# A change to a kernel

A Trainium2 kernel in raw Bass. Each change is traced through the code before it is run; then its result is given, and at the end why.

## The inputs

The reference program's inputs, by name, type and shape:

~~~text
L0_attn_x: float32 [4, 512, 256]
L0_attn_Wqkv: float32 [256, 768]
L0_attn_bqkv: float32 [768]
L0_attn_Wout: float32 [256, 256]
L0_attn_bout: float32 [256]
L0_ffn_gate_w: float32 [8, 256]
L0_ffn_gate_b: float32 [8]
L0_ffn_w1: float32 [8, 512, 256]
L0_ffn_b1: float32 [8, 512]
L0_ffn_w2: float32 [8, 256, 256]
L0_ffn_b2: float32 [8, 256]
L1_attn_Wq: float32 [256, 256]
L1_attn_bq: float32 [256]
L1_attn_Wk: float32 [128, 256]
L1_attn_bk: float32 [128]
L1_attn_Wv: float32 [128, 256]
L1_attn_bv: float32 [128]
L1_attn_Wo: float32 [256, 256]
L1_attn_bo: float32 [256]
L1_attn_rand_matrix: float32 [8, 16]
L1_ffn_W1: float32 [1024, 256]
L1_ffn_W2: float32 [256, 1024]
L1_ffn_W3: float32 [1024, 256]
~~~

## The kernel

This version passes the check below. Parts that the changes do not touch are left out, as marked.

~~~python
from contextlib import ExitStack
import numpy as np
import concourse.bass as bass
from concourse import mybir
ALU = mybir.AluOpType
ACT = mybir.ActivationFunctionType
F32 = mybir.dt.float32
F32R = mybir.dt.float32r
F16 = mybir.dt.float16
U32 = mybir.dt.uint32
I32 = mybir.dt.int32
AX_X = mybir.AxisListType.X
P = 128
BATCH, SEQ, D = 4, 512, 256
TOKENS = BATCH * SEQ
TILES = TOKENS // P
BATCH_P = P // BATCH
BT = SEQ // P
KC = D // P
EPS = 1e-5
E, I = 8, 256
# ... lines 22 to 24 left out
H, HD = 16, 16
# ... lines 26 to 28 left out
SK = 64
NB = 2 * -(-((2 * TOKENS + E * (P - 1)) // P) // 2)
LIVE = (2 * TOKENS + E * (P - 1)) // P
PAIRS = -(-LIVE // 2)
# ... lines 33 to 38 stand in the diff
REC = REC_W1 + REC_W2 + 2 * IC
EARLY = E // 2 + 1
def f32(ap):
    return ap.bitcast(F32)
# ... lines 43 to 48 left out
class Semaphores:
# ... lines 50 to 53 left out
    def __call__(self, name):
        self.held.append(self.nc.alloc_semaphore(name=f"{self.tag}_{name}"))
# ... lines 56 to 61 left out
class Norm:
    def __init__(self, nc, sem, g, tag, slots, rows=None):
        self.nc, self.g, self.slots, self.rows = nc, g, slots, rows
        s = lambda n: sem(f"{tag}_{n}")
# ... lines 66 to 70 left out
        self.turned = s("turned")
        self.hi_done = s("hi_done")
        self.lo_done = s("lo_done")
# ... lines 74 to 113 left out
    def rstd(self, pool, b):
# ... lines 115 to 140 left out
    def normalise(self, dve, b, x_block):
        nc, g, q = self.nc, self.g, self.slot(b)
        dve.wait_ge(self.rstd_done, b + 1)
        if not isinstance(b, int) or b >= self.slots:
            dve.wait_ge(self.turned, b - self.slots + 1)
# ... lines 146 to 149 left out
    def turn(self, pe, b, banks, taken=None):
        nc, g, q = self.nc, self.g, self.slot(b)
        pe.wait_ge(self.xn_done, b + 1)
        if not isinstance(b, int) or b >= self.slots:
            pe.wait_ge(taken or self.lo_done, b - self.slots + 1)
        for k in range(KC):
            for i in range(BT):
                last = nc.tensor.transpose(g.ps[:, banks + k, i * P:(i + 1) * P],
                                           self.xn()[:, q, i, k * P:(k + 1) * P], g.ident[:, :])
        last.then_inc(self.turned, 1)
    def high(self, act, b, banks, xt_hi):
        act.wait_ge(self.turned, b + 1)
        self.nc.scalar.activation(xt_hi, self.g.ps[:, banks:banks + KC, :], ACT.Copy) \
            .then_inc(self.hi_done, 1)
    def low(self, dve, b, banks, xt_hi, xt_lo):
        dve.wait_ge(self.hi_done, b + 1)
        self.nc.vector.tensor_tensor(xt_lo, self.g.ps[:, banks:banks + KC, :], f32(xt_hi),
                                     ALU.subtract).then_inc(self.lo_done, 1)
class Choice:
    def __init__(self, nc, sem, g, norm, xt_of, banks):
        self.nc, self.g, self.norm, self.xt_of, self.banks = nc, g, norm, xt_of, banks
# ... lines 171 to 174 left out
    def out_of_turn(self, act, b, banks):
        self.norm.high(act, b, banks, self.xt_of(b))
    def logits_of(self, pe, b, bank):
        nc, g = self.nc, self.g
        pe.wait_ge(self.norm.hi_done, b + 1)
        if b >= self.banks:
            pe.wait_ge(self.logits_added, b - self.banks + 1)
# ... lines 182 to 188 stand in the diff
        mine = slice(b * BT, (b + 1) * BT)
        dve.wait_ge(self.logits_ready, b + 1)
        nc.vector.tensor_tensor(g.logits[:, mine, :],
                                g.ps[:, bank, 0:BT * E].rearrange("p (t e) -> p t e", e=E),
                                g.gate_b[:, :].unsqueeze(1).to_broadcast([P, BT, E]), ALU.add) \
            .then_inc(self.logits_added, 1)
        dve.wait_ge(self.logits_added, b + 1)
        for t in range(b * BT, (b + 1) * BT):
            last = nc.vector.max(g.top[:, t, :], g.logits[:, t, :])
        last.then_inc(self.top_done, 1)
        dve.wait_ge(self.top_done, b + 1)
        for t in range(b * BT, (b + 1) * BT):
            last = nc.vector.max_index(g.top_at[:, t, :], g.top[:, t, :], g.logits[:, t, :])
        last.then_inc(self.at_done, 1)
def program(nc, ins, out):
    with ExitStack() as ctx:
        sb = lambda n, shape, dt=F32: ctx.enter_context(nc.sbuf_tensor(n, shape, dt))
        sem = lambda n: ctx.enter_context(nc.semaphore(n))
        g = Shared()
        g.ps = ctx.enter_context(nc.psum_tensor("ps", [P, 8, 512], F32))
        g.x = sb("x", [P, TILES, D])
        g.turned_dram = [nc.dram_tensor(f"x_turned{n}", (TOKENS, D), F32, kind="Internal").ap() for n in range(2)]
        g.ident = sb("ident", [P, P])
# ... lines 212 to 216 left out
        g.rstd = sb("rstd", [P, BATCH, BT])
        g.ones = sb("ones", [P, P], F32R)
# ... lines 219 to 221 left out
        g.blocks = sb("blocks", [P, NB])
        g.token = sb("token", [P, 2 * TILES], F16)
        g.spare = sb("spare", [P, NB])
        g.stand_in = sb("stand_in", [P, NB])
# ... lines 226 to 232 stand in the diff
        g.top = sb("top", [P, TILES, 8])
        g.top_at = sb("top_at", [P, TILES, 8], U32)
        g.low_dram = nc.dram_tensor("low_weights", (E // 2, P, REC_W1 + REC_W2), F32, kind="Internal").ap()
        g.route_dram = nc.dram_tensor("route_rows", (2 * TILES, P), F32, kind="Internal").ap()
# ... lines 237 to 240 left out
        g.back = nc.alloc_sbuf_tensor_at("back", [P, BATCH, 2, BT, D], F32, offset=nc.sbuf_base + 2 * 3 * D * 4)
        g.back_here = [sem(f"back_here{b}") for b in range(BATCH)]
        g.back_half = sem("back_half")
        g.w_early = nc.alloc_sbuf_tensor_at("w_early", [P, E, REC_W1 + REC_W2], F32R,
                                            offset=nc.sbuf_base + E * (REC_W1 + REC_W2) * 4)
# ... lines 246 to 254 left out
        one = KC * HID * 4
# ... lines 256 to 279 left out
        f.norm = Norm(nc, sem, g, "fea_norm", 2)
# ... lines 281 to 295 left out
def spin(nc, g, bank, count):
    for _ in range(count):
        nc.tensor.matmul(g.ps[:, bank, 0:P], g.ident[:, :], g.column[:, :], start=True, stop=True)
def x_of(g):
    return lambda b: (lambda i: g.x[:, b * BT + i, :])
class Region:
    def __init__(self, nc, ctx, name, size):
        self.nc, self.name = nc, name
        self.base = self.at = nc.sbuf_base
        self.end = self.base + size
        ctx.enter_context(nc.sbuf_tensor(name, [P, size // 4], F32))
    def __call__(self, name, shape, dt=F32):
        tensor = self.nc.alloc_sbuf_tensor_at(f"{self.name}_{name}", shape, dt, offset=self.at)
        self.at += -(-(2 if dt == F16 else 4) * int(np.prod(shape[1:])) // 32) * 32
        assert self.at <= self.end, (self.name, name, self.at - self.end)
# ... lines 311 to 317 stand in the diff
    exact = dict(allow_small_or_imprecise_dtypes=True)
    nc.gpsimd.iota(g.column[:, :], [[1, P]], base=0, channel_multiplier=0, **exact)
    nc.gpsimd.iota(g.blocks[:, :], [[P, NB]], base=0, channel_multiplier=0, **exact)
    nc.gpsimd.iota(g.token[:, :], [[-TOKENS - 1, 2], [P, TILES]], base=1, channel_multiplier=1, **exact)
    nc.gpsimd.iota(g.spare[:, :], [[P, NB]], base=REAL + 1, channel_multiplier=1, **exact)
    nc.gpsimd.iota(g.row[:, :], [[0, 1]], base=0, channel_multiplier=1, **exact)
    nc.gpsimd.iota(g.stand_in[:, :], [[0, NB]], base=1, channel_multiplier=1, **exact)
    nc.gpsimd.iota(g.ahead[:, :], [[1, P]], base=0, channel_multiplier=-1, **exact).then_inc(done, 1)
    pool.wait_ge(done, 1)
    nc.gpsimd.tensor_scalar(g.strict[:, :], g.ahead[:, :], 0.0, None, ALU.is_gt)
    nc.gpsimd.tensor_scalar(g.minus_low[:, :], g.row[:, :], float(LO_ROW), -1.0, ALU.is_ge, ALU.mult).then_inc(done, 1)
    pool.wait_ge(done, 2)
    nc.gpsimd.tensor_scalar(g.row_e[:, :], g.minus_low[:, :], float(LO_ROW), None, ALU.mult).then_inc(done, 1)
    pool.wait_ge(done, 3)
    nc.gpsimd.tensor_tensor(g.row_e[:, :], g.row_e[:, :], g.row[:, :], ALU.add).then_inc(done, 1)
# ... lines 333 to 339 left out
        last = nc.vector.scalar_tensor_tensor(out=g.x[:, t, :], in0=f.back[:, b % 3, r, i, :],
                                              scalar=g.route[:, r, t:t + 1], in1=g.x[:, t, :],
                                              op0=ALU.mult, op1=ALU.add)
    last.then_inc(f.combined, 1)
def experts_stage(nc, g, ins, which, x_dram, f):
    with ExitStack() as ctx:
        tag = f"moe{which}"
        sb = lambda n, shape, dt=F32: ctx.enter_context(nc.sbuf_tensor(f"{tag}_{n}", shape, dt))
        sem = Semaphores(nc, ctx, tag)
# ... lines 349 to 351 left out
        if which == 0:
# ... lines 353 to 355 left out
            offset = sb("offset", [P, TILES, E])
# ... lines 357 to 361 left out
        top_atf = sb("top_atf", [P, TILES, 2])
# ... lines 363 to 366 left out
        pos = sb("pos", [P, 2, 2 * TILES])
# ... lines 368 to 382 left out
        if which == 0:
            by_gate = units("by_gate", [P, 2, SEQ])
# ... lines 385 to 408 left out
        pick = narrow("pick", [P, 2, TILES, E])
# ... lines 410 to 412 left out
        spot = narrow("spot", [P, 2, TILES, E])
# ... lines 414 to 422 left out
        if which == 0:
            consts, small_here, xn_stored, pool_const = sem("consts"), sem("small_here"), sem("xn_stored"), sem("pool_const")
# ... lines 425 to 442 left out
        routed, margin_done, route_done, chosen_done = (
            sem("routed"), sem("margin_done"), sem("route_done"), sem("chosen_done"))
# ... lines 445 to 448 left out
        scattered = [sem(f"scattered{s}") for s in range(2)]
        x_turned, xhi_done, xlo_done, h_ready = sem("x_turned"), sem("xhi_done"), sem("xlo_done"), sem("h_ready")
        sig_done, gate_done, y_done, y_turned = sem("sig_done"), sem("gate_done"), sem("y_done"), sem("y_turned")
# ... lines 452 to 461 stand in the diff
        if which == 0:
            jobs = split(g.wqkv, "wqkv") + split(g.wout, "wout")
        else:
            jobs = [(flat(had_r[:, :, :]), later[:, 0:2 * P], flat(ins["had"]))]
            for at in (slice(0, HC // 2), slice(HC // 2, HC)):
                jobs.append((flat(part[0][:, at, :]), flat(part[1][:, at, :]), flat(ins["w2"][:, at, :])))
# ... lines 468 to 472 left out
        h_part = lambda j, half: g.ps[:, 2 * (j % 2):2 * (j % 2) + size(j), :].rearrange(
            "p i (c h f) -> p i c h f", c=IC, h=2)[:, :, :, half, :]
# ... lines 475 to 482 left out
        def _(sp):
            if which == 0:
                for b in range(BATCH):
                    sp.dma_start(g.x[:, b * BT:(b + 1) * BT, :], x_dram[:, b * BT:(b + 1) * BT, :]) \
# ... lines 487 to 493 stand in the diff
            def stored_low(e):
                sp.dma_start(f32(w[1][:, e, :]), g.low_dram[e - E // 2]).then_inc(low_here[e - E // 2], 16)
            def biases():
# ... lines 497 to 501 left out
            if which == 0:
                sp.dma_start(g.gate_b[:, :], ins["gate_b"].rearrange("(a e) -> a e", a=1).partition_broadcast(P)) \
                    .then_inc(small_here, 16)
                sp.dma_start(g.iota[:, :], ins["iota"]).then_inc(small_here, 16)
# ... lines 506 to 526 left out
            for j, (hi, _, source) in enumerate(jobs):
# ... lines 528 to 536 left out
                if which == 1 and j == 1:
                    for b in range(BATCH):
                        mine = slice(b * BT, (b + 1) * BT)
                        sp.dma_start(g.x[:, mine, :], by_sixteens(g.turned_dram[0])[:, mine, :]).then_inc(x_here[b], 16)
# ... lines 541 to 546 left out
            if which == 0:
                for half, here in ((0, g.back_half), (1, g.back_here[0])):
                    tiles = slice(2 * half, 2 * half + 2)
# ... lines 550 to 552 left out
            for b in range(BATCH if which == 1 else 0):
                if b >= 3:
                    sp.wait_ge(f.combined, 2 * (b - 2))
                for r in range(2):
                    rows = g.made_dram[r * TOKENS:(r + 1) * TOKENS, :]
                    mine = by_sixteens(rows)[:, b * BT:(b + 1) * BT, :]
                    sp.dma_start(f.back[:, b % 3, r, :, :], mine).then_inc(f.back_here[b % 3], 16)
# ... lines 560 to 566 stand in the diff
            def offsets(b):
                if b == 0:
                    pool.wait_ge(sums_out, 1)
                    pool.wait_ge(small_here, 32)
                pool.wait_ge(shift_done, b + 1)
                mine = offset[:, b * BT:(b + 1) * BT, :]
                nc.gpsimd.tensor_tensor(mine, gate_sums[:, :].unsqueeze(1).to_broadcast([P, BT, E]),
                                        shift[:, b, :].unsqueeze(2).to_broadcast([P, BT, E]), ALU.mult) \
                    .then_inc(offset_done, 1)
                pool.wait_ge(offset_done, 2 * b + 1)
                nc.gpsimd.tensor_tensor(mine, mine, g.gate_b[:, :].unsqueeze(1).to_broadcast([P, BT, E]), ALU.add) \
                    .then_inc(offset_done, 1)
# ... lines 579 to 592 left out
            at = lambda q, n: bass.IndirectOffsetOnAxis(ap=index[:, q, n:n + 1], axis=0)
            def gather(j):
                if j >= AHEAD:
                    pool.wait_ge(x_turned, j - AHEAD + 1)
                for i in range(size(j)):
                    nc.gpsimd.indirect_dma_start(out=xs[:, j % AHEAD, i, :], out_offset=None, in_=g.xn_dram[:, :],
                                                 in_offset=at(0, 2 * j + i)).then_inc(gathered[j % AHEAD], 16)
# ... lines 600 to 612 left out
            if which == 1:
                f.first_norm.rstd(pool, 0)
        @block.tensor
        def _(pe):
            def turn_biases():
                pe.wait_ge(b1_filled, 1)
                for q in range(2 * IC):
                    last = nc.tensor.transpose(Y_BANK[:, q * P:(q + 1) * P], b1_src[:, q, :], g.ident[:, :])
                last.then_inc(b1_turned, 1)
            if which == 0:
                def turn_rows(b):
                    pe.wait_ge(x_here[b], 16)
                    if b >= 2:
                        pe.wait_ge(rows_copied, b - 1)
                    for k in range(KC):
                        for i in range(BT):
                            last = nc.tensor.transpose(g.ps[:, 4 + 2 * (b % 2) + k, i * P:(i + 1) * P],
                                                       g.x[:, b * BT + i, k * P:(k + 1) * P], g.ident[:, :])
                    last.then_inc(rows_turned, 1)
# ... lines 632 to 638 stand in the diff
                    pe.wait_ge(rows_copied, b + 1)
# ... lines 640 to 664 stand in the diff
                turn_rows(3)
                gates(2)
                turn_gates(1)
                gates(3)
# ... lines 669 to 673 left out
            nc.tensor.matmul(g.ps[:, 2, 0:TILES * E], g.ones[:, :], by_expert, start=True, stop=True)
            nc.tensor.matmul(g.ps[:, 3, 0:TILES * E], g.strict[:, :], by_expert, start=True, stop=True) \
                .then_inc(ranked, 1)
            spin(nc, g, 4, 13)
            pe.wait_ge(routed, 16)
            spin(nc, g, 4, 13)
# ... lines 680 to 688 left out
            if which == 1:
                pe.wait_ge(route_done, 2)
                nc.tensor.transpose(g.ps[0:2 * TILES, 7, 0:P], route[:, :, :].rearrange("p r t -> p (r t)"),
                                    g.ident[:, :]).then_inc(route_turned, 1)
# ... lines 693 to 722 left out
            def first(j, mine=None, between=None):
                mine = mine or [expert(2 * j + i) for i in range(size(j))]
# ... lines 725 to 749 left out
            def second(j, mine=None):
                mine = mine or [expert(2 * j + i) for i in range(size(j))]
# ... lines 752 to 805 left out
        def _(act):
            def high(e):
                act.wait_ge(rec_here[e], 16)
                raw = w[1 if e < E - LOADED else 0]
                nc.scalar.activation(w[0][:, e, :], f32(raw[:, e, :]), ACT.Copy).then_inc(hi_split, 1)
            def high_biases():
                act.wait_ge(b2_here, 32)
                nc.scalar.activation(b2_hi[:, :], b2_src[:, :], ACT.Copy).then_inc(b_hi, 1)
                act.wait_ge(b1_turned, 1)
                nc.scalar.activation(b1_hi[:, :], Y_BANK, ACT.Copy).then_inc(b_hi, 1)
            def tables():
                if which == 0:
                    act.wait_ge(pool_const, 1)
                nc.scalar.activation(blocks_of[:, :, :], g.blocks[:, :].unsqueeze(2).to_broadcast([P, NB, 2 * TILES]),
                                     ACT.Copy)
                nc.scalar.activation(rows_of[:, :, :], g.column[:, :].unsqueeze(2).to_broadcast([P, P, TILES]),
                                     ACT.Copy).then_inc(tables_done, 1)
# ... lines 823 to 828 left out
            def copy_rows(b):
                act.wait_ge(rows_turned, b + 1)
                nc.scalar.activation(xt_of(b), g.ps[:, 4 + 2 * (b % 2):6 + 2 * (b % 2), :], ACT.Copy) \
                    .then_inc(rows_copied, 1)
            def copy_gates(b):
# ... lines 834 to 840 stand in the diff
                act.wait_ge(sums_ps, 1)
                nc.scalar.activation(gate_sums[:, :], g.ps[:, 3, 0:E], ACT.Copy).then_inc(sums_out, 1)
                copy_rows(1)
                copy_gates(0)
                copy_rows(2)
                copy_gates(1)
                copy_rows(3)
                copy_gates(2)
# ... lines 849 to 858 stand in the diff
                    high(e)
            else:
                tables()
                routes()
                for e in range(E):
                    if e == E - 2:
                        high_biases()
                    high(e)
                act.wait_ge(route_turned, 1)
                nc.scalar.activation(route_rows[:, :], g.ps[0:2 * TILES, 7, 0:P], ACT.Copy, scale=0.5) \
                    .then_inc(rows_out, 1)
            def high_x(j):
# ... lines 871 to 873 left out
                nc.scalar.activation(xb[0][:, j % 2, 0:size(j), :, :], x_bank(j), ACT.Copy).then_inc(xhi_done, 1)
# ... lines 875 to 879 left out
            def high_y(j):
# ... lines 881 to 883 left out
                nc.scalar.activation(yb[0][:, j % 2, 0:size(j), :, :], y_bank(j), ACT.Copy).then_inc(yhi_done, 1)
            def out(j):
# ... lines 886 to 888 left out
                nc.scalar.activation(made[:, j % 2, 0:size(j), :], o_bank(j), ACT.Copy).then_inc(out_done, 1)
            def high_later(j):
                act.wait_ge(later_here, 16 * (j + 1))
                hi = jobs[j][0]
                nc.scalar.activation(hi, later[:, 0:hi.shape[1]], ACT.Copy).then_inc(later_hi, 1)
# ... lines 894 to 907 left out
            if which == 1:
# ... lines 909 to 911 left out
                nc.scalar.activation(g.w3[0][:, :, :], w3_raw[:, :, :], ACT.Copy).then_inc(w3_hi, 1)
                act.wait_ge(mixed, 1)
                nc.scalar.activation(flat(g.w2[0][:, :, :]), flat(g.ps[:, 4:8, :]), ACT.Copy, scale=HID ** -0.5) \
                    .then_inc(w2_hi, 1)
                f.first_norm.high(act, 0, 0, f.xt[0][:, 0, :, :])
        @block.vector
        def _(dve):
# ... lines 919 to 922 left out
            def low_weights(e):
                dve.wait_ge(hi_split, e + 1)
                nc.vector.tensor_tensor(w[1][:, e, :], f32(w[1][:, e, :]), f32(w[0][:, e, :]), ALU.subtract) \
                    .then_inc(lo_split, 1)
            def choose(b):
                choice.choose(dve, b, b)
# ... lines 929 to 973 stand in the diff
                                               in1=Y_BANK, op0=ALU.mult, op1=ALU.add).then_inc(b_row, 1)
                nc.vector.scalar_tensor_tensor(out=b2_row[:, :], in0=f32(b2_hi[:, :]), scalar=g.minus_low[:, :],
                                               in1=b2_src[:, :], op0=ALU.mult, op1=ALU.add).then_inc(b_row, 1)
            if which == 0:
                normalise_and_choose()
            if which == 1:
                nc.vector.tensor_tensor(margin[:, :], g.top[:, :, 1], g.top[:, :, 0], ALU.subtract).then_inc(margin_done, 1)
                nc.vector.tensor_copy(top_atf[:, :, :], g.top_at[:, :, 0:2]).then_inc(routed, 1)
                dve.wait_ge(routed, 1)
                for r in range(2):
                    last = nc.vector.tensor_tensor(pick[:, r, :, :], top_atf[:, :, r:r + 1].to_broadcast([P, TILES, E]),
                                                   g.iota[:, :].unsqueeze(1).to_broadcast([P, TILES, E]), ALU.is_equal)
                last.then_inc(routed, 1)
            dve.wait_ge(routed, 2)
            nc.vector.tensor_tensor(chosen[:, :, :], pick[:, 0, :, :], pick[:, 1, :, :], ALU.add) \
                .then_inc(chosen_done, 1)
            nc.vector.memset(count[:, 3, :], 1.0)
            if which == 0:
                nc.vector.tensor_tensor(margin[:, :], top_atf[:, :, 1], top_atf[:, :, 0], ALU.subtract) \
# ... lines 993 to 1019 left out
            for r in range(2):
                last = nc.vector.tensor_tensor(spot[:, r, :, :], pick[:, r, :, :],
# ... lines 1022 to 1024 left out
            nc.vector.tensor_reduce(pos[:, 0, :], spot[:, :, :, :].rearrange("p r t e -> p (r t) e"), AX_X, ALU.add) \
                .then_inc(routed, 1)
            dve.wait_ge(routed, 14)
            nc.vector.tensor_scalar(pos[:, 1, :], pos[:, 0, :], -(P - 1) / 2, ROUND_P, ALU.add, ALU.add) \
                .then_inc(routed, 1)
            dve.wait_ge(routed, 15)
            nc.vector.tensor_scalar(pos_block[:, :], pos[:, 1, :], ROUND_P, None, ALU.subtract).then_inc(routed, 1)
            dve.wait_ge(routed, 16)
            nc.vector.tensor_tensor(pos_row[:, :], pos[:, 0, :], pos_block[:, :], ALU.subtract)
            dve.wait_ge(tables_done, 1)
            nc.vector.tensor_tensor(slot_is[:, :, :], blocks_of[:, :, :],
                                    pos_block[:, :].unsqueeze(1).to_broadcast([P, NB, 2 * TILES]), ALU.is_equal) \
                .then_inc(routed, 1)
            dve.wait_ge(routed, 17)
            nc.vector.tensor_tensor(slot_token[:, :, :], slot_is[:, :, :],
                                    g.token[:, :].unsqueeze(1).to_broadcast([P, NB, 2 * TILES]), ALU.mult)
            for r in range(2):
                mine = slice(r * TILES, (r + 1) * TILES)
# ... lines 1043 to 1050 stand in the diff
            nc.vector.tensor_scalar(index_f[:, 6, :], slots, 0.0, float(REAL + 1), ALU.is_lt, ALU.mult)
            nc.vector.scalar_tensor_tensor(out=index_f[:, 1, :], in0=slots, scalar=0.0, in1=g.stand_in[:, :],
                                           op0=ALU.is_equal, op1=ALU.mult)
            nc.vector.scalar_tensor_tensor(out=index_f[:, 2, :], in0=slots, scalar=0.0, in1=g.spare[:, :],
                                           op0=ALU.is_equal, op1=ALU.mult).then_inc(routed, 1)
# ... lines 1056 to 1065 left out
            nc.vector.tensor_tensor(past[:, :, :], g.blocks[:, :].unsqueeze(2).to_broadcast([P, NB, E]),
                                    ends.unsqueeze(1).to_broadcast([P, NB, E]), ALU.is_ge).then_inc(routed, 1)
            dve.wait_ge(routed, 21)
            nc.vector.tensor_reduce(owner[:, :], past[:, :, :], AX_X, ALU.add).then_inc(routed, 1)
# ... lines 1070 to 1101 left out
            def low_later(j):
                dve.wait_ge(later_hi, j + 1)
                hi, lo, _ = jobs[j]
# ... lines 1105 to 1139 left out
def attention_stage(nc, g, ins):
    with ExitStack() as ctx:
        sb = lambda n, shape, dt=F32: ctx.enter_context(nc.sbuf_tensor(f"att_{n}", shape, dt))
        sem = Semaphores(nc, ctx, "att")
# ... lines 1144 to 1180 left out
        a_done, b_done, rot_done, hi_done, lo_done = (
            sem("a_done"), sem("b_done"), sem("rot_done"), sem("hi_done"), sem("lo_done"))
# ... lines 1183 to 1191 left out
        norm = Norm(nc, sem, g, "norm", BATCH)
        after = Norm(nc, sem, g, "after", 2)
# ... lines 1194 to 1199 left out
        SHIFTED = ((0,), (1,), (2, 3))
# ... lines 1201 to 1218 left out
        def _(sp):
# ... lines 1220 to 1234 left out
            def place_shift(w):
                sp.wait_ge(q_out, w + CARRY + 1)
                for a in range(2):
                    at = 64 * a + 3 * HD
# ... lines 1239 to 1264 left out
        def _(pool):
# ... lines 1266 to 1291 left out
            def low(n):
                pool.wait_ge(hi_done, n + 1)
# ... lines 1294 to 1298 left out
                last.then_inc(lo_done, 1)
# ... lines 1300 to 1341 left out
        def _(pe):
# ... lines 1343 to 1373 left out
            def turn_stack(w, stack, bank, done):
# ... lines 1375 to 1379 left out
                last.then_inc(done, 1)
            def turn_q(w):
                pe.wait_ge(lo_done, 4 * min(w // PAIR + 1, BATCH))
# ... lines 1383 to 1392 left out
            def scores(t):
# ... lines 1394 to 1397 left out
                for a in range(2):
                    if t:
                        pe.wait_ge(max_done, 2 * t + a - 1)
                    at, col = slice(64 * a, 64 * a + 3 * HD), 0
# ... lines 1402 to 1407 left out
            def shifted(t):
# ... lines 1409 to 1411 left out
                for a in range(2):
                    if t:
                        pe.wait_ge(exp_done, 2 * t + a - 1)
                    at, col = slice(64 * a, 64 * a + 3 * HD + 1), 0
# ... lines 1416 to 1494 left out
            for i in (2, 3):
                pe.wait_ge(lo_done, i)
# ... lines 1497 to 1499 left out
            for t in range(ALL + LAG + 5):
# ... lines 1501 to 1574 left out
                if 0 <= tail < BATCH - 1:
                    if u == 14:
                        if front < BATCH:
                            pe.wait_ge(v_out, 4 * front + 1)
                        else:
                            pe.wait_ge(after.hi_done, 2)
# ... lines 1581 to 1637 left out
        def _(act):
            def high_x(b, k, bank):
# ... lines 1640 to 1642 left out
                nc.scalar.activation(xt[0][:, k, :], g.ps[:, bank, :], ACT.Copy).then_inc(xhi_done, 1)
            def out_qk(b, i, bank):
# ... lines 1645 to 1649 left out
                nc.scalar.activation(qk[:, n % 2, :], g.ps[:, bank, :], ACT.Copy).then_inc(qk_out, 1)
            def out_v(b, i, bank):
# ... lines 1652 to 1654 left out
                nc.scalar.activation(v[:, b % 2, i, :, 0:HD], g.ps[:, bank, 0:D].rearrange("p (h d) -> p h d", d=HD),
                                     ACT.Copy).then_inc(v_out, 1)
            def high(b, i):
                n = 4 * b + i
                act.wait_ge(rot_done, n + 1)
                if b >= 2:
                    act.wait_ge(q_ps, PAIR * (b - 1))
                    act.wait_ge(k_ps, PAIR * (b - 1))
                halves = rot[:, n % 2, :].rearrange("p (s h d) -> p s h d", s=2, d=HD)
                cols = lambda stack: stack[b % 2][:, i, :, :].rearrange("p h (c d) -> p h c d", d=HD)
                twice = lambda s: halves[:, s, :, :].unsqueeze(2).to_broadcast([P, H, 2, HD])
                nc.scalar.activation(cols(q_stack)[:, :, 0:3:2, :], twice(0), ACT.Copy)
                nc.scalar.activation(cols(k_stack)[:, :, 0:2, :], twice(1), ACT.Copy).then_inc(hi_done, 1)
            def out_q(w):
# ... lines 1669 to 1671 left out
                nc.scalar.activation(qt[:, w % 4, :], g.ps[:, 4, :], ACT.Copy).then_inc(q_out, 1)
# ... lines 1673 to 1680 left out
            def exponentials(t):
                w, step = t // STEPS, t % STEPS
                n = sum(SEQ - j * P for j in SHIFTED[step])
                at = part(SHIFTED[step][0])
# ... lines 1685 to 1690 left out
            def out_sums(group):
# ... lines 1692 to 1694 left out
                nc.scalar.activation(summed[:, group % 4, :], g.ps[:, 7, :], ACT.Copy).then_inc(sum_out, 1)
            def high_context(b, k, bank):
# ... lines 1697 to 1699 left out
                nc.scalar.activation(ct[0][:, k, :], g.ps[:, bank, :], ACT.Copy).then_inc(chi_done, 1)
# ... lines 1701 to 1707 left out
            nc.scalar.activation(b_hi[:, :], b_src[:, :], ACT.Copy).then_inc(b_hi_done, 1)
# ... lines 1709 to 1776 left out
        def _(dve):
# ... lines 1778 to 1790 left out
            def rope_a(n):
                dve.wait_ge(qk_out, n + 1)
                if n >= 2:
                    dve.wait_ge(lo_done, n - 1)
# ... lines 1795 to 1832 left out
            def normalise_group(q, bank):
# ... lines 1834 to 1838 left out
                mine = inv_sum[:, q, :].rearrange("p (i c) -> p i c", i=BT)
                nc.vector.reciprocal(mine, sums[:, :, :, HD]).then_inc(inv_done, 1)
# ... lines 1841 to 1848 left out
            def add(b, half, bank):
                dve.wait_ge(x_biased, b + 1)
                dve.wait_ge(out_ps, 2 * b + half + 1)
                rows = g.x[:, b * BT + 2 * half:b * BT + 2 * half + 2, :].rearrange("p t d -> p (t d)")
                nc.vector.tensor_tensor(rows, rows, g.ps[:, bank, :], ALU.add).then_inc(x_added, 1)
            def may_overwrite(m):
                if m == 0:
                    dve.wait_ge(xt_ps, 2 * BATCH)
                elif m == 1:
                    dve.wait_ge(lo_done, BT * BATCH)
                else:
                    dve.wait_ge(xn_stored[m - 2], 16)
                    dve.wait_ge(after.turned, m - 1)
# ... lines 1862 to 1877 left out
            def add_back(b, half):
# ... lines 1879 to 1882 left out
                for r in range(2):
                    if r:
                        dve.wait_ge(combined, 4 * b + 2 * half + 1)
# ... lines 1886 to 2004 left out
            for half in range(2):
                add(LAST, half, 2 + half)
                dve.wait_ge(x_added, 2 * LAST + half + 1)
# ... lines 2008 to 2015 left out
def hadamard_stage(nc, g, ins, which, out, stored, f):
    with ExitStack() as ctx:
        tag = f"had{which}"
        sb = lambda n, shape, dt=F32: ctx.enter_context(nc.sbuf_tensor(f"{tag}_{n}", shape, dt))
        sem = Semaphores(nc, ctx, tag)
# ... lines 2021 to 2036 left out
        norm = f.first_norm if which == 0 else f.next_norm
# ... lines 2038 to 2041 left out
        bank = lambda n, half: 2 * (n % 2) + half
# ... lines 2043 to 2046 left out
        def _(sp):
# ... lines 2048 to 2075 left out
        def _(pool):
# ... lines 2077 to 2101 left out
        def _(pe):
# ... lines 2103 to 2106 left out
            def first(n):
# ... lines 2108 to 2110 left out
                if c == 0:
                    pe.wait_ge(norm.lo_done, b + 1)
# ... lines 2113 to 2119 left out
            def second(n):
# ... lines 2121 to 2124 left out
                for i in range(BT):
                    o = g.ps[:, pair(b) + i // 2, (i % 2) * D:(i % 2 + 1) * D]
                    at = slice(i * P, (i + 1) * P)
# ... lines 2128 to 2135 left out
            def turn_tables():
                pe.wait_ge(f.widened, 1)
                pe.wait_ge(f.norm.lo_done, 1)
# ... lines 2139 to 2157 left out
        def _(act):
# ... lines 2159 to 2163 left out
            def high(n):
                act.wait_ge(y_done, n + 1)
                if n >= 4:
                    act.wait_ge(second_done, n - 3)
                nc.scalar.activation(yhi[:, n % 4, :], y[:, n % 2, :], ACT.Copy).then_inc(yhi_done, 1)
            sigmoid(0)
            for n in range(UNITS):
# ... lines 2171 to 2174 left out
                if which == 0 and n == UNITS - HC:
                    act.wait_ge(raw_here, 32)
                    for raw, w in zip(raws, (g.lqkv, g.lout)):
                        nc.scalar.activation(w[0][:, :, :], raw[:, :, :], ACT.Copy).then_inc(raw_hi, 1)
# ... lines 2179 to 2194 left out
        def _(dve):
# ... lines 2196 to 2227 left out
            for n in range(UNITS):
# ... lines 2229 to 2246 left out
                if which == 0 and b + 1 == BATCH:
# ... lines 2248 to 2250 left out
                    elif c == 2:
                        dve.wait_ge(norm.turned, BATCH - 1)
# ... lines 2253 to 2256 left out
def features_stage(nc, g, ins, f):
# ... lines 2258 to 2267 left out
    with ExitStack() as ctx:
        sb = lambda n, shape, dt=F32: ctx.enter_context(nc.sbuf_tensor(f"fea_{n}", shape, dt))
        sem = Semaphores(nc, ctx, "fea")
# ... lines 2271 to 2285 left out
        sums = sb("sums", [P, 2, HKV, H])
# ... lines 2287 to 2299 left out
        norm, next_norm = f.norm, f.next_norm
# ... lines 2301 to 2313 left out
        def _(sp):
# ... lines 2315 to 2321 left out
        def _(pool):
# ... lines 2323 to 2352 left out
        def _(pe):
# ... lines 2354 to 2365 left out
            def project(gr, c):
                pe.wait_ge(norm.lo_done, gr + 1)
# ... lines 2368 to 2374 left out
            def tile(t):
                gr, i = t // BT, t % BT
                at = slice(i * P, (i + 1) * P)
# ... lines 2378 to 2412 left out
            for s in STEPS:
# ... lines 2414 to 2416 left out
                mine, piece = values_of(s)
# ... lines 2418 to 2460 left out
        def _(act):
            def high(gr):
                if gr >= 2:
                    act.wait_ge(tile_ps, BT * (gr - 1))
                norm.high(act, gr, 0, xt[0][:, gr % 2, :, :])
# ... lines 2466 to 2475 left out
            def tables(gr):
# ... lines 2477 to 2479 left out
                nc.scalar.activation(table[:, gr % 2, :, :], g.ps[:, 0:2, :], ACT.Copy).then_inc(tables_done, 1)
# ... lines 2481 to 2490 left out
            def values(gr):
# ... lines 2492 to 2494 left out
                mine = v[:, BT * (gr % 2):BT * (gr % 2) + BT, :, :]
# ... lines 2496 to 2510 left out
            for s in STEPS:
# ... lines 2512 to 2525 left out
                mine, piece = values_of(s)
# ... lines 2527 to 2540 left out
        def _(dve):
# ... lines 2542 to 2586 left out
            def weigh(t):
# ... lines 2588 to 2591 left out
                nc.vector.tensor_tensor(
                    wv_prod[:, t % 2, :, :, :],
                    sums[:, t % 2, :, :].unsqueeze(3).to_broadcast([P, HKV, H, HD]),
                    v[:, t % 8, :, :].unsqueeze(2).to_broadcast([P, HKV, H, HD]), ALU.mult).then_inc(prod_done, 1)
# ... lines 2596 to 2636 left out
            dve.wait_ge(norm.turned, GROUPS)
# ... lines 2638 to 2679 left out
    arrays, ins = {}, {}
    for name, a in laid.items():
        arrays[f"in_{name}"] = _np.ascontiguousarray(a)
        ins[name] = nc.dram_tensor(f"in_{name}", a.shape, _mybir.dt.from_np(a.dtype), kind="ExternalInput").ap()
# ... lines 2684 to 2687 left out
~~~

## The check

Each version is built for the chip and then run in the instruction-level simulator with its race detector on. The run must end, and the outputs must be finite and agree with the reference within bounds. A version can fail by a data race, a semaphore race, a deadlock, NaN or inf, wrong values, a read of memory that it has not written, or a refusal by the build. The simulator fills memory that was never written with NaN and refuses most reads of bytes that still belong to an earlier tile.

## Change 1, to the kernel above

~~~diff
--- before.py
+++ after.py
@@ -33,6 +33,7 @@
 ODD = 2 * PAIRS - LIVE
 REAL = 2 * TOKENS
 LO_ROW = 32
+GATE_P = 32
 ROUND_P = 1.5 * 2.0 ** 23 * P
 REC_W1 = KC * 2 * I
 REC_W2 = IC * D
@@ -182,7 +183,7 @@
         for i in range(BT):
             for k in range(KC):
                 last = nc.tensor.matmul(g.ps[:, bank, i * E:(i + 1) * E], self.xt_of(b)[:, k, i * P:(i + 1) * P],
-                                        g.gate_w[:, k, :], start=(k == 0), stop=(k == KC - 1))
+                                        g.gate_w[:, k, 0:E], start=(k == 0), stop=(k == KC - 1))
         last.then_inc(self.logits_ready, 1)
     def choose(self, dve, b, bank):
         nc, g = self.nc, self.g
@@ -226,7 +227,7 @@
         g.row = sb("row", [P, 1])
         g.row_e = sb("row_e", [P, 1])
         g.minus_low = sb("minus_low", [P, 1])
-        g.gate_w = sb("gate_w", [P, KC, E])
+        g.gate_w = sb("gate_w", [P, KC, GATE_P])
         g.gate_b = sb("gate_b", [P, E])
         g.iota = sb("iota", [P, E])
         g.logits = sb("logits", [P, TILES, E])
@@ -311,7 +312,8 @@
         return tensor
     def again(self):
         self.at = self.base
-def constants(nc, pool, g, done):
+def constants(nc, pool, g, done, gate_cleared):
+    nc.gpsimd.memset(g.gate_w[:, :, :], 0.0).then_inc(gate_cleared, 1)
     nc.gpsimd.memset(g.neg_half[:, :], -0.5)
     nc.gpsimd.memset(g.eps[:, :], EPS)
     nc.gpsimd.memset(f32(g.ones[:, :]), 1.0)
@@ -452,10 +454,10 @@
         yhi_done, ylo_done, o_ready, out_done = sem("yhi_done"), sem("ylo_done"), sem("o_ready"), sem("out_done")
         if which == 0:
             norm = Norm(nc, sem, g, "norm", BATCH)
-            gate_here, sums_ps, sums_out, offset_done = (
-                sem("gate_here"), sem("sums_ps"), sem("sums_out"), sem("offset_done"))
-            rows_turned, rows_copied, gate_ps, gate_out, gate_turned, chosen_by = (
-                sem("rows_turned"), sem("rows_copied"), sem("gate_ps"), sem("gate_out"), sem("gate_turned"), sem("chosen_by"))
+            gate_cleared, gate_here, sums_ps, sums_out, offset_done = (
+                sem("gate_cleared"), sem("gate_here"), sem("sums_ps"), sem("sums_out"), sem("offset_done"))
+            rows_turned, rows_copied, logits_done = norm.turned, norm.hi_done, norm.lo_done
+            gate_ps, gate_out, gate_turned, chosen_by = sem("gate_ps"), sem("gate_out"), sem("gate_turned"), sem("chosen_by")
             xt_of = lambda b: xt[b // 2][:, b % 2, :, :]
         split = lambda t, name: [(t[0][:, k, :], t[1][:, k, :], ins[name][:, k, :]) for k in range(KC)]
         flat = lambda ap: ap.rearrange("p a n -> p (a n)")
@@ -487,7 +489,8 @@
                         .then_inc(x_here[b], 16)
                     if b == 0:
                         sp.dma_start(g.ident[:, :], ins["ident"]).then_inc(consts, 16)
-                        sp.dma_start(g.gate_w[:, :, :], ins["gate_w"]).then_inc(gate_here, 16)
+                        sp.wait_ge(gate_cleared, 1)
+                        sp.dma_start(g.gate_w[:, :, 0:E], ins["gate_w"]).then_inc(gate_here, 16)
             def record(e):
                 to = f32(w[1 if e < E - LOADED else 0][:, e, :])
                 sp.dma_start(to, ins["moe"][e][:, 0:REC_W1 + REC_W2]).then_inc(rec_here[e], 16)
@@ -560,7 +563,7 @@
         @block.gpsimd
         def _(pool):
             if which == 0:
-                constants(nc, pool, g, pool_const)
+                constants(nc, pool, g, pool_const, gate_cleared)
             nc.gpsimd.memset(b1_src[:, :, :], 0.0)
             nc.gpsimd.memset(b2_src[:, :], 0.0).then_inc(zeroed, 1)
             pool.wait_ge(zeroed, 1)
@@ -632,7 +635,7 @@
                 def sum_gates():
                     pe.wait_ge(gate_here, 16)
                     for k in range(KC):
-                        last = nc.tensor.matmul(g.ps[:, 3, 0:E], f32(g.ones[:, :]), g.gate_w[:, k, :],
+                        last = nc.tensor.matmul(g.ps[:, 3, 0:E], f32(g.ones[:, :]), g.gate_w[:, k, 0:E],
                                                 start=(k == 0), stop=(k == KC - 1))
                     last.then_inc(sums_ps, 1)
                 def gates(b):
@@ -640,25 +643,25 @@
                     if b == 3:
                         pe.wait_ge(sums_out, 1)
                     for k in range(KC):
-                        last = nc.tensor.matmul(g.ps[0:E, b, :], g.gate_w[:, k, :], xt_of(b)[:, k, :],
-                                                start=(k == 0), stop=(k == KC - 1))
+                        last = nc.tensor.matmul(g.ps[k * GATE_P:(k + 1) * GATE_P, b, :], g.gate_w[:, k, :],
+                                                xt_of(b)[:, k, :], start=True, stop=True)
                     last.then_inc(gate_ps, 1)
                 def turn_gates(b):
                     pe.wait_ge(gate_out, b + 1)
                     for i in range(BT):
-                        last = nc.tensor.transpose(g.ps[:, b, i * E:(i + 1) * E], by_gate[0:E, b % 2, i * P:(i + 1) * P],
-                                                   g.ident[0:E, 0:E])
+                        both = slice(0, KC * GATE_P)
+                        last = nc.tensor.transpose(g.ps[:, b, i * KC * GATE_P:(i + 1) * KC * GATE_P],
+                                                   by_gate[both, b % 2, i * P:(i + 1) * P], g.ident[both, both])
                     last.then_inc(gate_turned, 1)
                 pe.wait_ge(pool_const, 1)
-                for _ in range(11):
+                for _ in range(8):
                     nc.tensor.matmul(g.ps[:, 0, 0:P], g.column[:, :], g.column[:, :], start=True, stop=True)
                 pe.wait_ge(consts, 16)
                 turn_rows(0)
                 sum_gates()
-                spin(nc, g, 2, 3)
                 turn_rows(1)
+                spin(nc, g, 2, 2)
                 gates(0)
-                spin(nc, g, 2, 2)
                 turn_rows(2)
                 gates(1)
                 turn_gates(0)
@@ -834,7 +837,8 @@
                 act.wait_ge(gate_ps, b + 1)
                 if b >= 2:
                     act.wait_ge(gate_turned, b - 1)
-                nc.scalar.activation(by_gate[0:E, b % 2, :], g.ps[0:E, b, :], ACT.Copy).then_inc(gate_out, 1)
+                both = slice(0, KC * GATE_P)
+                nc.scalar.activation(by_gate[both, b % 2, :], g.ps[both, b, :], ACT.Copy).then_inc(gate_out, 1)
             if which == 0:
                 tables()
                 copy_rows(0)
@@ -849,10 +853,9 @@
                 copy_gates(3)
                 normalise(0)
                 normalise(1)
-                high(0)
                 normalise(2)
                 normalise(3)
-                for e in range(1, 4):
+                for e in range(4):
                     high(e)
                 high_biases()
                 for e in range(4, E):
@@ -929,45 +932,51 @@
             def logits(b):
                 dve.wait_ge(gate_turned, b + 1)
                 dve.wait_ge(offset_done, 2 * b + 2)
-                for i in range(BT):
-                    t = b * BT + i
-                    last = nc.vector.scalar_tensor_tensor(out=g.logits[:, t, :], in0=g.ps[:, b, i * E:(i + 1) * E],
-                                                          scalar=g.rstd[:, b, i:i + 1], in1=offset[:, t, :],
-                                                          op0=ALU.mult, op1=ALU.add)
-                last.then_inc(chosen_by, 1)
-            def choose_best():
-                top, at = top_atf, pos[:, 0, 0:TILES]
-                equal, numbered = spot[:, 0, :, :], spot[:, 1, :, :]
-                done = BATCH
+                for k, other in enumerate((offset, g.logits)):
+                    if k:
+                        dve.wait_ge(logits_done, 2 * b + 1)
+                    for i in range(BT):
+                        t, at = b * BT + i, (i * KC + k) * GATE_P
+                        last = nc.vector.scalar_tensor_tensor(out=g.logits[:, t, :], in0=g.ps[:, b, at:at + E],
+                                                              scalar=g.rstd[:, b, i:i + 1], in1=other[:, t, :],
+                                                              op0=ALU.mult, op1=ALU.add)
+                    last.then_inc(logits_done, 1)
+            def choose_best(half):
+                mine = slice(half * TILES // 2, (half + 1) * TILES // 2)
+                some = [P, TILES // 2, E]
+                value, top, at = g.logits[:, mine, :], top_atf[:, mine, :], pos[:, 0, mine]
+                equal, numbered = spot[:, 0, mine, :], spot[:, 1, mine, :]
+                dve.wait_ge(logits_done, 4 * half + 4)
+                done = 10 * half
                 for r in range(2):
-                    dve.wait_ge(chosen_by, done)
-                    nc.vector.tensor_reduce(top[:, :, r], g.logits[:, :, :], AX_X, ALU.max).then_inc(chosen_by, 1)
+                    nc.vector.tensor_reduce(top[:, :, r], value, AX_X, ALU.max).then_inc(chosen_by, 1)
                     dve.wait_ge(chosen_by, done + 1)
-                    nc.vector.tensor_tensor(equal, g.logits[:, :, :], top[:, :, r:r + 1].to_broadcast([P, TILES, E]),
-                                            ALU.is_equal).then_inc(chosen_by, 1)
+                    nc.vector.tensor_tensor(equal, value, top[:, :, r:r + 1].to_broadcast(some), ALU.is_equal) \
+                        .then_inc(chosen_by, 1)
                     dve.wait_ge(chosen_by, done + 2)
                     nc.vector.scalar_tensor_tensor(out=numbered, in0=equal, scalar=-float(E),
-                                                   in1=g.iota[:, :].unsqueeze(1).to_broadcast([P, TILES, E]),
+                                                   in1=g.iota[:, :].unsqueeze(1).to_broadcast(some),
                                                    op0=ALU.mult, op1=ALU.add).then_inc(chosen_by, 1)
                     dve.wait_ge(chosen_by, done + 3)
                     nc.vector.tensor_reduce(at, numbered, AX_X, ALU.min).then_inc(chosen_by, 1)
                     dve.wait_ge(chosen_by, done + 4)
-                    last = nc.vector.tensor_tensor(pick[:, r, :, :], numbered,
-                                                   at.unsqueeze(2).to_broadcast([P, TILES, E]), ALU.is_equal)
+                    last = nc.vector.tensor_tensor(pick[:, r, mine, :], numbered, at.unsqueeze(2).to_broadcast(some),
+                                                   ALU.is_equal)
                     if r == 0:
                         last.then_inc(chosen_by, 1)
                         dve.wait_ge(chosen_by, done + 5)
-                        nc.vector.scalar_tensor_tensor(out=g.logits[:, :, :], in0=pick[:, 0, :, :], scalar=-1e30,
-                                                       in1=g.logits[:, :, :], op0=ALU.mult, op1=ALU.add) \
-                            .then_inc(chosen_by, 1)
+                        nc.vector.scalar_tensor_tensor(out=value, in0=pick[:, 0, mine, :], scalar=-1e30,
+                                                       in1=value, op0=ALU.mult, op1=ALU.add).then_inc(chosen_by, 1)
                         done += 6
-                last.then_inc(routed, 2)
+                        dve.wait_ge(chosen_by, done)
+                last.then_inc(routed, 1)
             def normalise_and_choose():
                 for b in range(BATCH):
                     stats(b)
-                for b in range(BATCH):
-                    logits(b)
-                choose_best()
+                for half in range(2):
+                    logits(2 * half)
+                    logits(2 * half + 1)
+                    choose_best(half)
             def bias_rows():
                 dve.wait_ge(b_hi, 2)
                 nc.vector.scalar_tensor_tensor(out=b1_row[:, :], in0=f32(b1_hi[:, :]), scalar=g.minus_low[:, :],
@@ -1043,8 +1052,9 @@
                 nc.vector.tensor_tensor(slot_row[:, r, :, :], rows_of[:, :, :],
                                         pos_row[:, mine].unsqueeze(1).to_broadcast([P, P, TILES]), ALU.is_equal) \
                     .then_inc(spread, 1)
-            GAP = 1
-            low_weights(0)
+            GAP = 2 if which == 0 else 1
+            for e in range(GAP):
+                low_weights(e)
             dve.wait_ge(tokens_ps, 1)
             slots = g.ps[:, 1, 0:NB]
             nc.vector.tensor_scalar(index_f[:, 0, :], slots, 0.0, float(TOKENS + 1), ALU.is_lt, ALU.mult)
~~~

### Trace

1. Hunks in order.
 - Constant `GATE_P = 32`.
 - `logits_of` reads `g.gate_w[:, k, 0:E]`.
 - `gate_w` becomes [128, 2, 32].
 - `constants` gains a memset of `gate_w` and semaphore `gate_cleared`.
 - `rows_turned`, `rows_copied` and `logits_done` become `norm.turned`, `norm.hi_done` and `norm.lo_done`.
 - SP waits on `gate_cleared`, then loads columns 0:E.
 - `sum_gates` reads 0:E.
 - `gates` writes partitions 0:32 and 32:64 of bank b; `turn_gates` writes 256 columns of bank b; warm-up counts change and one spin moves.
 - `copy_gates` handles 64 partitions.
 - ACT moves `high(0)` after `normalise(3)`.
 - DVE `logits` takes two passes; `choose_best` runs per half; `GAP` is 2 for `which == 0`.

2. `gate_w`: who writes columns 8..31, and before which read? `nc.gpsimd.memset(g.gate_w[:, :, :], 0.0).then_inc(gate_cleared, 1)` writes all 64 words per partition. SP does `sp.wait_ge(gate_cleared, 1)`, then the DMA into 0:E, which gives `gate_here` 16. PE waits `gate_here, 16` in `sum_gates`, ahead of every `gates(b)`. The chain memset, SP wait, DMA, PE wait orders both the zeros and the weights. Without the SP wait the memset could land on the loaded weights; it is present. The memset is the first Pool instruction in `constants`, which opens the Pool block apart from nothing printed before it, so SP's wait needs nothing from SP. Closed.

3. Shapes of the gate matmul. For k=0 the stationary operand is [128, 32], the moving operand is [128, 512], and the output is partitions 0:32 of bank b; for k=1 it is partitions 32:64. Each writes 512 fp32, one bank. Does `start=True` at k=1 clear k=0's result? The Trainium skill's PSUM page gives the zero region as the bank times the 32-partition quadrants written, and clears only bits, not data. The second matmul touches quadrant 1 only, and neither accumulates afterwards. Output starts 0 and 32 are legal column tiles. Both use all 128 rows, so they are not different row tiles contending for one bank. Closed.

4. `copy_gates(b)` waits `gate_ps, b + 1`, incremented by the k=1 matmul; matmuls complete in program order. It reads 64 partitions, all written because M is 32 rather than 8: this is why the zero columns matter. `by_gate` is [P, 2, SEQ], so 64 partitions fit. Slot reuse: b=2 waits `gate_turned` 1, after transposes of slot 0; b=3 waits 2. Closed.

5. `turn_gates(b)` waits `gate_out, b + 1`, so bank b has been read before it is overwritten. Input [64, 128], identity [64, 64], output [128, 64] at columns 64i; the last trip i=3 ends at 256, within 512. Column 64i + 32k + e holds gate e of half k. `logits` reads `at = (i * KC + k) * GATE_P`, namely 64i + 32k, width 8. For i=3, k=1 that is 224:232. The layouts agree.

6. Bank use by the moved spin. `spin(nc, g, 2, 2)` writes bank 2 before `gates(0)`; `gates(2)` writes bank 2 later on the same engine, and ACT reads bank 2 only after `gate_ps` 3. Bank 3 holds the sums, and `gates(3)` waits `sums_out`. The row banks are 4 to 7. `column` and `ident` are covered by `pool_const` and `consts`. No collision follows.

7. PE and ACT progress. PE: rows 0, sums, rows 1, gates 0, rows 2 (needs `rows_copied` 1), gates 1 (needs 2), turn 0 (needs `gate_out` 1), rows 3 (needs `rows_copied` 2), gates 2 (needs `rows_copied` 3). ACT: rows 0, sums, rows 1, gates 0, rows 2, gates 1, rows 3, gates 2. Each ACT item's PE producer lies ahead of PE's wait on that item: turn 0 precedes rows 3, and needs only gates 0 copied. ACT's `copy_gates(2)` needs `gate_turned` 1, also earlier. No cycle.

8. Semaphore reuse: can Norm's own code increment or wait on these three? In printed Norm code, `turned` is incremented in `turn`, `hi_done` in `high`, `lo_done` in `low`; none of them is called in the printed `which == 0` path. `normalise` waits on `turned` only where `b >= self.slots`; slots is BATCH = 4 and b is at most 3. Parts of Norm are left out (66 to 70, 74 to 148) and are not guessed at. In the printed code each semaphore has one producer: PE, ACT and DVE respectively. Closed for printed lines.

9. DVE `logits`: k=0 writes `g.logits` from `offset`, increments to 2b+1; k=1 waits 2b+1 and adds bank columns for the second half; increments to 2b+2. For b=0 the values are 1, 2; b=1: 3, 4; b=3: 7, 8. The value 2b+1 cannot be met by an earlier set, which ends at 2b. The wait supplies the read-after-write order that the Trainium skill's VectorE page says its DRAIN does not give. `ps0*rstd + offset + ps1*rstd` equals the old sum times rstd plus offset, up to fp32 rounding.

10. `choose_best(half)` waits 4 for half 0 and 8 for half 1, matching step 9. Slices are 0:8 and 8:16. `chosen_by` in a half: reduce 1, equal 2, numbered 3, minimum 4, pick 5, logits 6, then 7, 8, 9, 10. The r=1 reduce runs after `dve.wait_ge(chosen_by, done)` with 6. The last pick has no `chosen_by` increment, so the half adds 10 and half 1 starts at `10 * half`. Its first wait is 11, met only by its own reduce. At r=1, `numbered` is rewritten after pick r=0, covered by the wait at 5.

11. Does the half 0 final pick race with half 1? Half 1 uses other tile columns of `numbered`, `pos`, `top_atf` and `pick`. `routed` receives 1 from each half, and `dve.wait_ge(routed, 2)` covers both before `chosen`. Printed waits on higher `routed` values keep their base of 2. Waits on `chosen_by` in omitted lines, if any, are not decided here.

12. ACT order and `GAP`. DVE now does `low_weights(0)` and `low_weights(1)`, needing `hi_split` 1 and 2. ACT reaches those after `normalise(0..3)`, then `high(0)`, `high(1)` with `rec_here`. Could `normalise(3)` need DVE work beyond that point? The statistics are issued first, in `stats(b)`, and `offsets` already feed logits; with four slots no reuse wait applies in the printed method. The wrapper at 823 to 828 is left out. `hi_split` still rises in order e = 0..7, so `low_weights(e)` meets its own expert. The remaining use of `GAP` after `index_f` is left out; the printed replacement loop covers exactly experts below `GAP`, and gives the old single call when `which == 1`.

13. Space: `gate_w` grows by 2*24*4 = 192 bytes per partition; the total cannot be formed. Semaphores drop by one: ten names become nine in that group.

14. Weighing. Nothing printed fails. The riskiest new access is the 64-partition read and transpose of gate data; it is closed by the full memset ordered through `sp.wait_ge(gate_cleared, 1)` and `pe.wait_ge(gate_here, 16)`. The residual risks are unseen uses of `chosen_by`, `GAP` and the Norm semaphores, and close gate choices under changed rounding. The forecast is a pass.

Verdict before the run: it passes the check (chance of passing: 80 in 100).

### Result

The version passed the check. It also gave the right result on a Trainium2 chip.

## Why change 1 passed

A near version failed with a data race:

~~~text
PsumBankConflict: PSUM bank conflict (core 0): PE WRITE(ps) and the earlier PE WRITE(ps) both use PSUM bank 0, partitions 0-31, and nothing orders them: the earlier instruction is PE instruction #41 and engine PE is only synchronized with PE instructions through #30. PSUM collision: two Tensor Engine matmuls from different row tiles (stationary operands at SBUF partitions 0 and 32, tiling mode 32x128) write the same PSUM bank quadrant (partitions 0-127 and 0-127) without ordering. The PE array runs different row tiles of one tiling mode concurrently; on trn2 this is NRT error 1004 (PSUM_COLLISION) at 4 or more fp32 columns per matmul and silently wrong sums at 1-2 columns.
[cut]
~~~

From that version to this one:

~~~diff
--- before.py
+++ after.py
@@ -650,9 +650,7 @@
                     pe.wait_ge(gate_out, b + 1)
                     for i in range(BT):
-                        for k in range(KC):
-                            mine = slice(k * GATE_P, k * GATE_P + E)
-                            last = nc.tensor.matmul(g.ps[:, b, i * E:(i + 1) * E], by_gate[mine, b % 2, i * P:(i + 1) * P],
-                                                    g.ident[mine, mine], is_transpose=True,
-                                                    start=(k == 0), stop=(k == KC - 1))
+                        both = slice(0, KC * GATE_P)
+                        last = nc.tensor.transpose(g.ps[:, b, i * KC * GATE_P:(i + 1) * KC * GATE_P],
+                                                   by_gate[both, b % 2, i * P:(i + 1) * P], g.ident[both, both])
                     last.then_inc(gate_turned, 1)
                 pe.wait_ge(pool_const, 1)
@@ -935,10 +933,13 @@
                 dve.wait_ge(gate_turned, b + 1)
                 dve.wait_ge(offset_done, 2 * b + 2)
-                for i in range(BT):
-                    t = b * BT + i
-                    last = nc.vector.scalar_tensor_tensor(out=g.logits[:, t, :], in0=g.ps[:, b, i * E:(i + 1) * E],
-                                                          scalar=g.rstd[:, b, i:i + 1], in1=offset[:, t, :],
-                                                          op0=ALU.mult, op1=ALU.add)
-                last.then_inc(logits_done, 1)
+                for k, other in enumerate((offset, g.logits)):
+                    if k:
+                        dve.wait_ge(logits_done, 2 * b + 1)
+                    for i in range(BT):
+                        t, at = b * BT + i, (i * KC + k) * GATE_P
+                        last = nc.vector.scalar_tensor_tensor(out=g.logits[:, t, :], in0=g.ps[:, b, at:at + E],
+                                                              scalar=g.rstd[:, b, i:i + 1], in1=other[:, t, :],
+                                                              op0=ALU.mult, op1=ALU.add)
+                    last.then_inc(logits_done, 1)
             def choose_best(half):
                 mine = slice(half * TILES // 2, (half + 1) * TILES // 2)
@@ -946,5 +947,5 @@
                 value, top, at = g.logits[:, mine, :], top_atf[:, mine, :], pos[:, 0, mine]
                 equal, numbered = spot[:, 0, mine, :], spot[:, 1, mine, :]
-                dve.wait_ge(logits_done, 2 * half + 2)
+                dve.wait_ge(logits_done, 4 * half + 4)
                 done = 10 * half
                 for r in range(2):
~~~

The easiest break was the join of the two gate halves, now held in partitions 0-31 and 32-63 of `by_gate`. In the near version each `i` issued two TensorE instructions, with `mine = slice(k * GATE_P, k * GATE_P + E)`. Their stationary operands start at SBUF partitions 0 and 32, yet both write `g.ps[:, b, i * E:(i + 1) * E]`. The message names exactly those starts, tiling mode 32x128 and bank 0, so `turn_gates(0)` is the likely place. Its rule, also in the Trainium skill's PSUM page, is that different row tiles of one tiling mode may not write one bank quadrant at the same time; issue order on TensorE is no protection.

This version reads `both = slice(0, KC * GATE_P)`, 64 partitions from 0, in one transpose for each `i`. No second row tile remains. Each transpose leaves two blocks of 32 columns, and DVE adds the first `E` columns of each: `at = (i * KC + k) * GATE_P`, with `dve.wait_ge(logits_done, 2 * b + 1)` between the passes. `choose_best` therefore waits for `4 * half + 4`.

The wider read needs all 64 partitions written: the ordered memset of `gate_w` gives `gates` 32 stationary columns per half. Those matmuls contract over all 128 partitions and write separate quadrants.

The trace in hindsight. The forecast was right. Steps 5 and 9 supported it by matching the transpose columns to the two ordered DVE passes. No step that carries the verdict is false; step 8 only misstates which lines of `Norm` are left out, since lines 114 and 141 to 145 are printed and line 149 is not. Step 3 tested row tiles only for `gates`; no step asked it of `turn_gates`, where the near version failed, although step 5 had the single 64-partition input on paper. Step 14 credited that access to the memset and `gate_here` order, which is needed but is not what removes the row-tile conflict. Steps 8, 11 and 12 left open omitted uses of Norm's semaphores, `chosen_by` and `GAP`; the passing run settles that none fails the check. The run on a chip gave the right result, which also settles the rounding doubt for that input.

To carry over. When a contraction is split into partition groups and rejoined through TensorE, list the start partition of each stationary operand against the PSUM bank and quadrant it writes: two row tiles of one tiling mode in one bank quadrant need ordering beyond TensorE's issue order.
